# A change to a kernel

A Trainium2 kernel in raw Bass. Each change is traced through the code before it is run; then its result is given, and at the end why.

## The inputs

From the reference program:

~~~python
kernel_name = 'mk_xattn_seq_d2_seqx_r4_a7b5fe'
~~~

The reference program's inputs, by name, type and shape:

~~~text
x: float32 [16, 128, 512]
ctx_2048: float32 [16, 128, 512]
mask_1x1xSxS2_fc1: float32 [1, 1, 128, 128]
mask_Bx1xSxS2_ff1: float32 [16, 1, 128, 128]
mask_BxS2_bf1: bool [16, 128]
L0_xattn_ln1_s: float32 [512]
L0_xattn_ln1_b: float32 [512]
L0_xattn_w_qkv: float32 [512, 1536]
L0_xattn_b_qkv: float32 [1536]
L0_xattn_w_ao: float32 [512, 512]
L0_xattn_b_ao: float32 [512]
L0_xattn_ln2_s: float32 [512]
L0_xattn_ln2_b: float32 [512]
L0_xattn_w_q: float32 [512, 512]
L0_xattn_b_q: float32 [512]
L0_xattn_w_kv: float32 [512, 1024]
L0_xattn_b_kv: float32 [1024]
L0_xattn_w_co: float32 [512, 512]
L0_xattn_b_co: float32 [512]
L0_xattn_ln3_s: float32 [512]
L0_xattn_ln3_b: float32 [512]
L0_xattn_w1: float32 [512, 2048]
L0_xattn_b1: float32 [2048]
L0_xattn_w2: float32 [2048, 512]
L0_xattn_b2: float32 [512]
L1_xattn_Wq: float32 [512, 512]
L1_xattn_Wk: float32 [512, 512]
L1_xattn_Wv: float32 [512, 512]
L1_xattn_Wo: float32 [512, 512]
L1_xattn_ln_gamma: float32 [512]
L1_xattn_ln_beta: float32 [512]
L1_xattn_gate: float32 [1]
~~~

## The kernel

This version passes the check below. Parts that the changes do not touch are left out, as marked.

~~~python
from collections import namedtuple
from contextlib import ExitStack
import concourse.bass as bass
from concourse import mybir
NB, T, H = 16, 128, 512
NH, HD = 16, 32
KC = H // 128
GB = 2
GT = GB * T
NG = NB // GB
FF = 4 * H
NPAIR = FF // 256
# ... lines 13 to 17 left out
A, B, D = 0, 1, 2
# ... lines 19 to 31 left out
Step = namedtuple("Step", "phase b prev ends units fill weight ahead")
# ... lines 33 to 38 left out
def attention_steps(phase):
    steps = []
    for b in range(NB):
        odd, q = b % 2, b // 2
        fill, units = None, [None] * 3
# ... lines 44 to 59 left out
        if b < 12 or (phase == A and b < 14):
            units = [(phase, q + 1, 3 * odd + i) for i in range(3)]
        elif phase == A:
            units = [(B, 0, 3 * odd + i) for i in range(3)]
        elif b < 14:
            units = [(phase, 7, (0, 4)[odd]), (phase, 7, (1, 5)[odd]), None]
        elif phase == B:
            units = [None, (phase, 7, (2, 3)[odd]), None]
        else:
            units = [(phase, 7, (2, 3)[odd]), None, None]
        weight = None if phase == D or (phase == B and b >= 14) else (b // 4 + (4, 8)[phase], b % 4)
        steps.append(Step(phase, b, b > 0 or phase == B, b > 1 or phase == B, units, fill, weight, None))
    return steps
STEPS = [attention_steps(p) for p in (A, B, D)]
for _p in (A, B, D):
    _next = STEPS[_p][1:] + (STEPS[B][:1] if _p == A else [])
    STEPS[_p] = [s._replace(ahead=n.fill) for s, n in zip(STEPS[_p], _next)] + STEPS[_p][len(_next):]
FILLS = ([ln_fill(0, 0, 0), ln_fill(0, 1, 1)] + [s.fill for p in (A, B) for s in STEPS[p] if s.fill]
         + [mlp_fill(q) for q in range(1, NG)] + [ln_fill(3, 0, 1), raw_fill(D, 0, 0), ln_fill(3, 1, 1)]
         + [s.fill for s in STEPS[D] if s.fill])
BEFORE = dict(zip(FILLS[1:], FILLS))
STEP_FILLS = ({s.fill for p in (A, B, D) for s in STEPS[p] if s.fill} | {ln_fill(3, 1, 1)}) - {FILLS[2]}
CHUNKS = [(u, c) for u in (2, 0, 1, 3) for c in range(KC)]
CHUNKS += [_s.weight for _s in STEPS[A] + STEPS[B] if _s.weight]
# ... lines 84 to 101 left out
for _s in STEPS[A] + STEPS[B]:
# ... lines 103 to 113 left out
for _p in (A, B, D):
    if _p == D:
        _ORDER += [(D, 0, n) for n in range(6)]
    _ORDER += [u for s in STEPS[_p] for u in s.units if u]
HALF_COUNT = {u: n + 1 for n, u in enumerate(_ORDER)}
PLACE = {u: n for p in (A, B, D) for s in STEPS[p] for n, u in enumerate(s.units) if u}
# ... lines 120 to 130 left out
def build(nc, x, enc, mask_a, mask_b, mask_d, weights, columns, rows, gate, ident_in, out):
# ... lines 132 to 134 left out
    with ExitStack() as ctx:
# ... lines 136 to 168 left out
        ps = ctx.enter_context(nc.psum_tensor("psum", [128, 8, 512], f32))
        S_BANK, F_BANK, T_BANK, U_BANK = 0, 2, 4, 6
        spread = nc.dram_tensor("row_sums_spread", (4, KC * T), f32, kind="Internal").ap()
        xs = [x] + [nc.dram_tensor(f"stream{n}", (NB * T, H), f32, kind="Internal").ap() for n in (1, 2, 3)] + [out]
# ... lines 173 to 200 left out
        s_rc = sem("row_sums_out")
# ... lines 202 to 209 left out
        s_th = sem("tanh")
        s_wlod = sem("w_lo_by_dve")
        s_stat = sem("ln_statistics")
        s_xhat = sem("normalised")
        s_fhi = sem("fill_hi")
        s_rlo = sem("raw_fill_lo")
        s_mba = sem("mask_bias_of_a")
        s_mb = sem("mask_bias_made")
        s_mb2 = sem("mask_bias_inf")
        s_masked = sem("masked")
        s_max = sem("row_max")
        s_rt = sem("row_sum_inverse")
        s_rq = sem("last_row_sum_inverse")
        s_scaled = sem("last_rows_scaled")
        s_cx = sem("ctx_normalised")
        s_ptd = sem("probT_by_dve")
        s_clo = sem("ctx_lo")
        s_v = sem("v_out")
        s_x = sem("stream_updated")
        s_in = sem("tanh_argument")
        s_gy = sem("gelu_twice")
        s_ghi = sem("gelu_hi")
        s_glo = sem("gelu_lo")
        s_power = sem("minus_half_set")
        s_rstd0 = sem("ln_rstd_of_first_tile")
        s_wlo = sem("w_lo")
        s_rstd = sem("ln_rstd")
        s_flo = sem("fill_lo")
        s_biased = sem("biased")
        s_resb = sem("residual_plus_bias")
        heads = lambda v: v.rearrange("p (h n) -> p h n", n=T)
        hidden_x, hidden_w = (v[:, :, :, :].rearrange("p g c n -> p (g c n)") for v in (qT, kT))
        hx = lambda n: hidden_x[:, 512 * (n % 4):512 * (n % 4) + 512]
        hw = lambda n: hidden_w[:, 512 * (n % 4):512 * (n % 4) + 512]
        slot_of = lambda unit: unit % SLOTS
# ... lines 245 to 251 stand in the diff
            return F_BANK if fill in STEP_FILLS else T_BANK
        def source(fill):
            if fill.ln is None:
                return enc if fill.phase == B else xs[3]
            return (x, xs[1], xs[2], enc)[fill.ln]
        def bias_row(name):
            return rows[ROW[name]:ROW[name] + 1, :].to_broadcast([128, H])
        def sp_program():
            def load_tiles(fill):
                was = BEFORE.get(fill)
                for t in range(GB):
                    if was:
                        if was.ln is None:
                            sp.wait_ge(s_fr, 2 * was.n + t + 1)
                        else:
                            sp.wait_ge(s_flo, 2 * was.n + t + 1)
                    dst = lnx[:, t, :]
                    src = source(fill)[bass.ds(fill.q * GT + t * T, T), :]
                    sp.dma_start(dst, src).then_inc((s_rawx if fill.ln is None else s_lnx)[t], 16)
            def load_chunk(chunk):
                buf, n = STAGE_OF[chunk]
                if n > 1:
                    was = STAGED[buf][n - 2]
                    if was in LO_COUNT_DVE:
                        sp.wait_ge(s_wlod, LO_COUNT_DVE[was])
                    else:
                        sp.wait_ge(s_wlo, LO_COUNT[was])
                sp.dma_start(raw[:, buf, :], weights[chunk[0], chunk[1], :, :]).then_inc(s_raw[buf], 16)
            def load_residual(slot, n, stream, row):
                if n > 0:
                    sp.wait_ge(s_store[slot], 16 * n)
                sp.dma_start(res[:, slot, :], xs[stream][bass.ds(row * T, T), :]).then_inc(s_res[slot], 16)
            def store_residual(slot, count, stream, row):
                sp.wait_ge(s_x, count)
                sp.dma_start(xs[stream][bass.ds(row * T, T), :], res[:, slot, :]).then_inc(s_store[slot], 16)
# ... lines 287 to 310 left out
            def step(st):
                g = item(st)
                if st.ends and g not in (2, 34):
                    store_stream(g - 3)
                if st.ends:
# ... lines 316 to 322 left out
                if st.prev:
# ... lines 324 to 347 left out
            for st in STEPS[A]:
# ... lines 349 to 353 left out
            for st in STEPS[B]:
# ... lines 355 to 394 left out
            load_tiles(STEPS[D][0].fill)
            for st in STEPS[D]:
# ... lines 397 to 404 left out
        def pe_program():
            def half_out(phase, q, n):
                name, half = HALVES[phase][n]
                if name != "v":
                    pe.wait_ge(s_qk, qk_count(phase, q, n))
                elif phase == D:
                    pe.wait_ge(s_va, 2 * q + half + 1)
                else:
                    pe.wait_ge(s_v, 16 * phase + 2 * q + half + 1)
            def project(phase, q, n, bank, parts=(0, 1)):
                name, half = HALVES[phase][n]
                unit = UNITS[phase][name]
                slot = slot_of(unit)
                buf = q % 2 if phase == A else int((name == "q") == (phase == B))
                if 0 in parts:
                    last = half if name == "v" else 1
                    if phase == A:
                        pe.wait_ge(s_flo, 2 * ln_fill(0, q, 0).n + last + 1)
                    elif phase == B and name != "q":
                        pe.wait_ge(s_rlo, 2 * raw_fill(B, q, 0).n + last + 1)
                    elif phase == B:
                        pe.wait_ge(s_flo, 2 * ln_fill(1, q, 0).n + last + 1)
                    elif name != "q":
                        pe.wait_ge(s_flo, 2 * ln_fill(3, q, 0).n + last + 1)
                    else:
                        pe.wait_ge(s_rlo, 2 * raw_fill(D, q, 0).n + last + 1)
                    if q == 0:
                        if (unit, KC - 1) in LO_COUNT_DVE:
                            pe.wait_ge(s_wlod, LO_COUNT_DVE[unit, KC - 1])
                        else:
                            pe.wait_ge(s_wlo, LO_COUNT[unit, KC - 1])
                        if unit == 1:
                            pe.wait_ge(s_wlod, LO_COUNT_DVE[1, 1])
                for part in parts:
                    if name == "v":
                        tok = slice(T * half, T * half + T)
                        for c in range(2 * part, 2 * part + 2):
                            for i, (a, w) in enumerate(((xhi, whi), (xhi, wlo), (xlo, whi))):
                                mm = pe.matmul(ps[:, bank, :], a[:, buf, c, tok], w[:, slot, c, :],
                                               start=c == 0 and i == 0, stop=c == KC - 1 and i == 2)
                    else:
                        o = slice(128 * (2 * half + part), 128 * (2 * half + part) + 128)
                        for c in range(KC):
                            for i, (w, a) in enumerate(((whi, xhi), (whi, xlo), (wlo, xhi))):
                                mm = pe.matmul(ps[:, bank, GT * part:GT * part + GT], w[:, slot, c, o], a[:, buf, c, :],
                                               start=c == 0 and i == 0, stop=c == KC - 1 and i == 2)
                if 1 in parts:
                    mm.then_inc(s_half, 1)
            def scores(g, before):
                phase, q, half, gp = g // 16, (g % 16) // 2, g % 2, (g // 2) % 2
                pe.wait_ge(s_qk, 32 * phase + 4 * q + 4)
                if g % 16 or phase == B:
                    pe.wait_ge(s_masked, 2 * g)
                if before:
                    fill_out(before)
                if g == 32:
                    pe.wait_ge(s_x, 48)
                tk = slice(T * half, T * half + T)
                for c in range(KC):
                    for j in range(4):
                        r = slice(32 * j, 32 * j + 32)
                        mm = pe.matmul(ps[:, S_BANK + j, T * c:T * c + T], qT[r, gp, c, tk], kT[r, gp, c, tk],
                                       start=True, stop=True)
                mm.then_inc(s_scores, 1)
            def fill_out(fill):
                if fill.ln is None:
                    pe.wait_ge(s_rlo, 2 * fill.n + 2)
                else:
                    pe.wait_ge(s_y, fill.n + 1)
            def transpose_prob(g, c, before):
                bank = T_BANK + c % 2
                if g == 47:
                    pe.wait_ge(s_scaled, c + 1)
                else:
                    pe.wait_ge(s_exp, 4 * g + c + 1)
                if c >= 2:
                    if c % 2 == 0:
                        pe.wait_ge(s_pta, 2 * g + 1)
                    else:
                        pe.wait_ge(s_ptd, 2 * g + 1)
                elif before:
                    fill_out(before)
                else:
                    pe.wait_ge(s_cx, 2 * (g - 1) + c + 1)
                for j in range(4):
                    s = T * (4 * c + j)
                    mm = pe.transpose(ps[:, bank, T * j:T * j + T], prob[:, g % 2, s:s + T], ident[:, :])
# ... lines 492 to 499 stand in the diff
                    pe.wait_ge(s_x, g - 1 if g < 32 else g + 15)
                pe.transpose(ps[0:NH, row_sum_bank(g), 0:T], rtotal[:, g % 2, :], ident[:, :]).then_inc(s_r, 1)
            def row_sums_out(g):
                pe.wait_ge(s_rc, g + 1)
            def times_v(g):
                phase, q, gp, half = g // 16, (g % 16) // 2, (g // 2) % 2, g % 2
                pe.wait_ge(s_pta, 2 * g + 2)
                pe.wait_ge(s_ptd, 2 * g + 2)
                if phase == D:
                    pe.wait_ge(s_va, 2 * q + half + 1)
                else:
                    pe.wait_ge(s_v, 16 * phase + 2 * q + half + 1)
                for c in range(KC):
                    for j in range(4):
                        h = 4 * c + j
                        mm = pe.matmul(ps[32 * j:32 * j + 32, T_BANK + c // 2, T * c:T * c + T], vv[:, gp, half, h * HD:h * HD + HD],
                                       prob[:, g % 2, T * h:T * h + T], start=True, stop=True)
                    mm.then_inc(s_pv, 1)
            def fill_transpose(fill, before):
                if fill == ln_fill(3, 1, 1):
                    pe.wait_ge(s_x, 32 + 2 * (NG - 1))
                elif fill in STEP_FILLS:
                    pe.wait_ge(s_masked, 2 * before + 2)
                elif isinstance(before, Fill):
                    fill_out(before)
                elif before is not None:
                    pe.wait_ge(s_cx, 2 * before + 2)
                for t in range(GB):
                    if fill.ln is None:
                        pe.wait_ge(s_rawx[t], 16 * (fill.n + 1))
                    else:
                        pe.wait_ge(s_xhat, 2 * fill.n + t + 1)
                    for c in range(KC):
                        mm = pe.transpose(ps[:, fill_bank(fill) + t, 128 * c:128 * c + 128], lnx[:, t, 128 * c:128 * c + 128], ident[:, :])
                    mm.then_inc(s_fr if fill.ln is None else s_ft, 1)
            def project_out(g):
                slot = slot_of(UNITS[g // 16]["o"])
                if g % 16 == 0:
                    pe.wait_ge(s_wlo, LO_COUNT[UNITS[g // 16]["o"], KC - 1])
# ... lines 539 to 547 left out
            def w1(p, halves=(0, 1)):
                g, jp = divmod(p, NPAIR)
                unit, bank, gp = W1_UNIT[jp // 2], U_BANK + hidden_bank(p), (g + 1) % 2
# ... lines 551 to 563 left out
                if 1 in halves:
                    mm.then_inc(s_h, 1)
            def w2(p):
                g, j = divmod(p, NPAIR)
                unit, gb = W2_UNIT[j // 2], gelu_buffer(p)
                slot = slot_of(unit)
                pe.wait_ge(s_glo, p + 1)
                if g == 0 and j % 2 == 0:
                    pe.wait_ge(s_wlo, LO_COUNT[unit, KC - 1])
                for t in range(GB):
                    acc = 2 * (1 - g % 2) + t
                    if j == 0:
                        if g == 0:
                            pe.wait_ge(s_masked, 64)
                        elif g > 1:
                            pe.wait_ge(s_x, 32 + 2 * (g - 2) + t + 1)
                    n = 0
                    for e in range(2):
                        tok = slice(GT * e + T * t, GT * e + T * t + T)
                        for a, w in ((chi, whi), (chi, wlo), (clo, whi)):
                            mm = pe.matmul(ps[:, acc, :], a[:, gb, tok], w[:, slot, 2 * (j % 2) + e, :],
                                           start=j == 0 and n == 0, stop=j == NPAIR - 1 and n == 5)
                            n += 1
                mm.then_inc(s_w2, 1)
            def w1_bank_free(p):
                if p == 0:
                    half_out(B, 7, 4)
                elif p < 5:
                    pe.wait_ge(s_hx, p)
                elif p == 5:
                    pe.wait_ge(s_x, 32)
                else:
                    pe.wait_ge(s_hx, p - 1)
            def step(i, st):
                phase, b = st.phase, st.b
# ... lines 599 to 604 stand in the diff
                    scores(g, ln_fill(3, 1, 1))
                else:
                    scores(g, was.fill if was and was.fill in STEP_FILLS else None)
# ... lines 608 to 614 stand in the diff
                if st.prev:
                    row_sums(g - 1)
                    transpose_prob(g - 1, 0, {1: FILLS[2], 33: raw_fill(D, 0, 0)}.get(g))
# ... lines 618 to 625 stand in the diff
                    transpose_prob(g - 1, 2, None)
# ... lines 627 to 633 stand in the diff
                    half_out(*st.units[1])
                    project_out(g - 2)
            def last_steps_of_b():
                for b in (14, 15):
                    g, unit = 16 + b, (B, 7, b - 12)
                    times_v(g - 2)
                    scores(g, mlp_fill(0) if b == 14 else None)
                    w1_bank_free(2 * b - 28)
                    w1(2 * b - 28)
                    row_sums(g - 1)
                    transpose_prob(g - 1, 0, None)
                    transpose_prob(g - 1, 1, None)
                    row_sums_out(g - 1)
                    project(*unit, U_BANK + 1)
                    transpose_prob(g - 1, 2, None)
                    transpose_prob(g - 1, 3, None)
                    w1_bank_free(2 * b - 27)
                    w1(2 * b - 27)
                    half_out(*unit)
                    project_out(g - 2)
                times_v(30)
                w2(0)
                row_sums(31)
                transpose_prob(31, 0, None)
                transpose_prob(31, 1, None)
                row_sums_out(31)
                project_out(30)
                transpose_prob(31, 2, None)
                transpose_prob(31, 3, None)
                w1_bank_free(4)
                w1(4)
                times_v(31)
                w2(1)
                project_out(31)
# ... lines 668 to 678 stand in the diff
                row_sums_out(45)
                project_out(44)
                times_v(45)
                scores(47, None)
                half_out(D, 7, 2)
                project(D, 7, 3, U_BANK)
                row_sums(46)
                transpose_prob(46, 0, None)
                transpose_prob(46, 1, None)
                row_sums_out(46)
                project_out(45)
                transpose_prob(46, 2, None)
                transpose_prob(46, 3, None)
                times_v(46)
                transpose_prob(47, 0, None)
                transpose_prob(47, 1, None)
                half_out(D, 7, 3)
                project_out(46)
                transpose_prob(47, 2, None)
                transpose_prob(47, 3, None)
                times_v(47)
                project_out(47)
            def warm_up(times):
                for k in range(times):
                    pe.transpose(ps[:, U_BANK + 1, 128 * (k % 4):128 * (k % 4) + 128], ident[:, :], ident[:, :])
            def first_values():
                def product(t, a, w, c, first, last):
                    return pe.matmul(ps[:, U_BANK + t, :], a[:, 0, c, T * t:T * t + T], w[:, 2, c, :], start=first, stop=last)
                for t in range(GB):
                    pe.wait_ge(s_fhi, t + 1)
                    for c in range(KC):
                        if t == 0:
                            pe.wait_ge(s_whi, HI_COUNT[2, c])
                        product(t, xhi, whi, c, c == 0, False)
                for c in range(KC):
# ... lines 714 to 730 left out
            half_out(A, 0, 4)
            project(A, 0, 0, U_BANK)
            half_out(A, 0, 5)
            project(A, 0, 1, U_BANK + 1)
            fill_transpose(FILLS[1], FILLS[0])
            half_out(A, 0, 0)
            project(A, 0, 2, U_BANK)
            half_out(A, 0, 1)
            project(A, 0, 3, U_BANK + 1)
            for phase in (A, B):
                for i, st in enumerate(STEPS[phase]):
                    if phase == A and i == 0:
                        half_out(A, 0, 2)
                        half_out(A, 0, 3)
# ... lines 745 to 764 left out
            project(D, 0, 0, U_BANK)
            w2(NG * NPAIR - 1)
            pe.wait_ge(s_hx, NG * NPAIR)
            project(D, 0, 1, U_BANK + 1)
            fill_transpose(ln_fill(3, 1, 1), None)
            for n in range(2, 6):
                half_out(D, 0, n - 2)
                project(D, 0, n, U_BANK + n % 2)
            half_out(D, 0, 4)
            half_out(D, 0, 5)
            for i, st in enumerate(STEPS[D]):
# ... lines 776 to 778 left out
        def act_program():
# ... lines 780 to 800 left out
            def qk_out(phase, q, n):
                name, half = HALVES[phase][n]
                gp, bank = q % 2, U_BANK + unit_bank(phase, q, n)
# ... lines 804 to 818 left out
            def v_out(q, n):
                half = HALVES[D][n][1]
                bank = U_BANK + unit_bank(D, q, n)
                turn = 16 + q
                act.wait_ge(s_half, half_count(D, q, n))
                act.wait_ge(s_pv, 4 * (2 * (turn - 2) + half + 1))
                act.activation(vv[:, q % 2, half, :], ps[:, bank, :], ACT.Copy).then_inc(s_va, 1)
            def half_out(phase, q, n):
                if HALVES[phase][n][0] != "v":
                    qk_out(phase, q, n)
                elif phase == D:
                    v_out(q, n)
# ... lines 831 to 844 left out
            def row_sums_out(g):
                act.wait_ge(s_r, g + 1)
                if g:
                    act.wait_ge(s_rst, 16 * g)
                act.activation(rsumT[:, :], ps[0:NH, row_sum_bank(g), 0:T], ACT.Copy).then_inc(s_rc, 1)
# ... lines 850 to 876 left out
            def fill_hi(fill):
                for t in range(GB):
                    src = ps[:, fill_bank(fill) + t, :].rearrange("p (c n) -> p c n", c=KC)
                    act.wait_ge(s_fr, 2 * fill.n + t + 1)
                    if t == 0:
                        inputs_free(fill)
                    act.activation(xhi[:, fill.buf, :, T * t:T * t + T], src, ACT.Copy).then_inc(s_rhi, 1)
            def fill_out(fill):
                if fill.ln is None:
                    fill_hi(fill)
                else:
                    fill_scale(fill)
            def tanh(p):
                act.wait_ge(s_in, p + 1)
                act.activation(hw(p), hw(p), ACT.Tanh, scale=GELU_A * GELU_C).then_inc(s_th, 1)
            def hidden_out(p):
                jp, bank = p % NPAIR, U_BANK + hidden_bank(p)
                act.wait_ge(s_h, p + 1)
                if p == 0:
                    act.wait_ge(s_scores, 30)
                elif p == 2:
                    act.wait_ge(s_scores, 32)
                elif p >= 4:
                    act.wait_ge(s_gy, p - 3)
                for e in range(2):
                    col = COL["b1"] + 2 * jp + e
                    ins = act.activation(hx(p)[:, GT * e:GT * e + GT], ps[:, bank, GT * e:GT * e + GT], ACT.Identity,
                                         bias=cols[:, col:col + 1])
                ins.then_inc(s_hx, 1)
                act.wait_ge(s_hx, p + 1)
                if p >= 4:
                    act.wait_ge(s_glo, p - 3)
                act.activation(hw(p), hx(p), ACT.Square).then_inc(s_sq, 1)
            def step(st):
                g = item(st)
                if st.ends:
                    context_hi(g - 2, 0)
                    context_hi(g - 2, 1)
                if st.ends:
                    row_sums_out(g - 1)
                half_out(*st.units[0])
                if st.prev and not st.ends:
                    half_out(*st.units[1])
                    row_sums_out(g - 1)
                if st.prev:
# ... lines 922 to 936 stand in the diff
                if g == 1:
                    split(STEPS[A][0].weight)
                if st.weight and g:
                    split(st.weight)
            def last_steps_of_b():
                for b in (14, 15):
                    g = 16 + b
                    context_hi(g - 2, 0)
                    context_hi(g - 2, 1)
                    for chunk in LATE[b][:3]:
                        split(chunk)
                    row_sums_out(g - 1)
                    prob_out(g - 1, 0)
                    hidden_out(2 * b - 28)
                    exps(g, 0)
                    prob_out(g - 1, 2)
                    exps(g, 1)
                    hidden_out(2 * b - 27)
                    exps(g, 2)
                    exps(g, 3)
                    split(LATE[b][3])
                    tanh(b - 14)
                context_hi(30, 0)
                context_hi(30, 1)
                for chunk in LATE[NB][:2]:
                    split(chunk)
                row_sums_out(31)
                prob_out(31, 0)
                tanh(2)
                split(LATE[NB][2])
                prob_out(31, 2)
                split(LATE[NB][3])
                hidden_out(4)
                context_hi(31, 0)
                context_hi(31, 1)
            def last_steps_of_d():
                context_hi(44, 0)
                context_hi(44, 1)
                row_sums_out(45)
# ... lines 976 to 979 left out
                half_out(D, 7, 2)
# ... lines 981 to 984 left out
                row_sums_out(46)
                prob_out(46, 0)
                exps(47, 0)
                half_out(D, 7, 3)
# ... lines 989 to 991 left out
                exps(47, 2)
                context_hi(46, 1)
                exps(47, 3)
                prob_out(47, 0)
                prob_out(47, 2)
                context_hi(47, 0)
                context_hi(47, 1)
            act.wait_ge(s_power, 1)
            act.activation(gatec[:, 1:2], power[:, 0:1], ACT.Tanh).then_inc(s_table, 1)
            act.wait_ge(s_first, 32)
            for c in range(KC):
                split((2, c))
            act.wait_ge(s_ft, 2)
            for c in range(KC):
                cs = slice(128 * c, 128 * c + 128)
                ins = act.activation(lnx[:, 1, cs], ps[:, T_BANK + 1, cs], ACT.Identity,
                                     bias=cols[:, COL["ln1_b"] + c:COL["ln1_b"] + c + 1],
                                     scale=cols[:, COL["ln1_s"] + c:COL["ln1_s"] + c + 1])
            ins.then_inc(s_y, 1)
            for u in (0, 1):
                whole = prob[:, u, :].rearrange("p (c n) -> p c n", c=KC)
                act.wait_ge(s_start[u], 16)
                for c in range(KC):
                    act.activation(whi[:, u, c, :], whole[:, c, :], ACT.Copy).then_inc(s_whi, 1)
            half_out(A, 0, 0)
            half_out(A, 0, 1)
            fill_scale(FILLS[1])
            half_out(A, 0, 2)
            half_out(A, 0, 3)
            for c in range(KC):
                split((3, c))
            act.wait_ge(s_const, 48)
            act.wait_ge(s_table, 1)
            act.activation(gatec[:, 1:2], gatec[:, 0:1], ACT.Tanh).then_inc(s_tanh, 1)
            for phase in (A, B):
                for st in STEPS[phase]:
# ... lines 1028 to 1036 stand in the diff
                hidden_out(p)
                if jp == (5 if g == 0 else 4):
                    fill_scale(mlp_fill(g + 1) if g < NG - 1 else ln_fill(3, 0, 1))
                if (g, jp) == (0, 6):
                    for c in range(KC):
                        split((15, c))
                if g == NG - 1 and jp in LAST_SPLITS:
                    unit, c = LAST_SPLITS[jp]
                    split((unit, c))
                    split((unit, c + 1))
            fill_hi(raw_fill(D, 0, 0))
            tanh(NG * NPAIR - 1)
            half_out(D, 0, 0)
            half_out(D, 0, 1)
            fill_scale(ln_fill(3, 1, 1))
            for n in range(2, 6):
                half_out(D, 0, n)
            for c in range(KC):
                split((19, c))
            for st in STEPS[D]:
                if st.b < 14:
                    step(st)
            last_steps_of_d()
        def dve_program():
            def split(chunk):
                unit, c = chunk
                slot = slot_of(unit)
                buf, n = STAGE_OF[chunk]
                dve.wait_ge(s_whi, HI_COUNT[chunk])
                dve.tensor_tensor(wlo[:, slot, c, :], raw[:, buf, :], whi[:, slot, c, :].bitcast(f32),
                                  ALU.subtract).then_inc(s_wlod, 1)
            def statistics(fill):
                n = fill.n
                for t in range(GB):
                    dve.wait_ge(s_lnx[t], 16 * (n + 1))
                    if n:
# ... lines 1073 to 1168 left out
            def v_out(phase, q, n):
                name, half = HALVES[phase][n]
                if name != "v" or phase == D:
                    return
                bank = U_BANK + unit_bank(phase, q, n)
                turn = 8 * phase + q
                dve.wait_ge(s_half, half_count(phase, q, n))
                if turn >= 2:
                    dve.wait_ge(s_pv, 4 * (2 * (turn - 2) + half + 1))
                if phase == B and q == 0:
                    dve.wait_ge(s_row, 16)
                dve.tensor_tensor(vv[:, q % 2, half, :], ps[:, bank, :], brow[:, ROW_SLOT["AB"[phase] + "_v"], :],
                                  ALU.add).then_inc(s_v, 1)
            def stream(g):
                par = g % 2
                dve.wait_ge(s_o, g + 1)
                if g // 16 == D:
                    dve.wait_ge(s_res[par], 16 * (g // 2 + 1 + 8))
                    dve.scalar_tensor_tensor(res[:, par, :], ps[:, out_bank(g), :], gatec[:, 1:2], res[:, par, :],
                                             ALU.mult, ALU.add).then_inc(s_x, 1)
                else:
                    dve.wait_ge(s_resb, g + 1)
                    dve.tensor_tensor(res[:, par, :], ps[:, U_BANK + 1, :], res[:, par, :], ALU.add).then_inc(s_x, 1)
            def gelu_hi(p):
                dve.wait_ge(s_th, p + 1)
                dve.scalar_tensor_tensor(hw(p), hw(p), 1.0, hx(p), ALU.add, ALU.mult).then_inc(s_gy, 1)
                dve.wait_ge(s_gy, p + 1)
                if p == 3:
                    dve.wait_ge(s_o, 32)
                elif p in (1, 2):
                    dve.wait_ge(s_w2, p)
                elif p:
                    dve.wait_ge(s_w2, p - 1)
                dve.tensor_scalar(chi[:, gelu_buffer(p), :], hw(p), 0.5, None, ALU.mult).then_inc(s_ghi, 1)
            def gelu_lo(p):
                dve.wait_ge(s_ghi, p + 1)
                dve.scalar_tensor_tensor(clo[:, gelu_buffer(p), :], hw(p), 0.5, chi[:, gelu_buffer(p), :].bitcast(f32),
                                         ALU.mult, ALU.subtract).then_inc(s_glo, 1)
# ... lines 1207 to 1209 left out
            def mlp_out(g):
                for t in range(GB):
                    dve.wait_ge(s_w2, NPAIR * (g + 1))
                    dve.wait_ge(s_resb, 32 + 2 * g + t + 1)
                    dve.tensor_tensor(res[:, t, :], ps[:, 2 * (1 - g % 2) + t, :], res[:, t, :], ALU.add).then_inc(s_x, 1)
            def scale_rows(g, quarter):
                par = g % 2
                hs = slice(4 * quarter, 4 * quarter + 4)
                P = heads(prob[:, par, 512 * quarter:512 * quarter + 512])
                dve.wait_ge(s_exp, 4 * g + quarter + 1)
                if quarter == 0:
                    dve.wait_ge(s_r, g - 1)
                dve.reciprocal(rtotal[:, par, hs], total[:, par, hs]).then_inc(s_rq, 1)
                dve.wait_ge(s_rq, quarter + 1)
                dve.tensor_tensor(P, P, rtotal[:, par, hs].unsqueeze(2).to_broadcast([128, 4, T]), ALU.mult).then_inc(s_scaled, 1)
            def step(st):
                phase, b, g = st.phase, st.b, item(st)
                if st.ends:
                    context(g - 2, 0)
                    context(g - 2, 1)
                make_mask_bias(g)
                mask_scores(g, 0)
                if st.ends:
                    inverse_sums(g - 1)
                mask_scores(g, 1)
                if st.prev and not st.ends:
                    inverse_sums(g - 1)
                if st.ends:
                    context_lo(g - 2, 0)
                    context_lo(g - 2, 1)
                if st.prev:
                    prob_out(g - 1, 1)
                v_out(*st.units[0])
                row_max(g, 0)
                if st.fill and st.fill.ln is None:
                    fill_split(st.fill)
                row_max(g, 1)
                if st.fill and st.fill.ln is not None:
                    fill_split(st.fill)
# ... lines 1249 to 1259 stand in the diff
                for b in (14, 15):
                    g = 16 + b
                    context(g - 2, 0)
                    context(g - 2, 1)
                    make_mask_bias(g)
                    mask_scores(g, 0)
                    mask_scores(g, 1)
                    inverse_sums(g - 1)
                    context_lo(g - 2, 0)
                    context_lo(g - 2, 1)
                    prob_out(g - 1, 1)
                    row_max(g, 0)
                    row_max(g, 1)
                    prob_out(g - 1, 3)
                    v_out(B, 7, b - 12)
                    if b == 15:
                        gelu_hi(0)
                        gelu_lo(0)
                    tanh_argument(b - 14)
                    stream(g - 2)
                context(30, 0)
                context(30, 1)
                inverse_sums(31)
                context_lo(30, 0)
                context_lo(30, 1)
                prob_out(31, 1)
                tanh_argument(2)
                gelu_hi(1)
                gelu_lo(1)
                stream(30)
                prob_out(31, 3)
                tanh_argument(3)
                context(31, 0)
                context(31, 1)
                context_lo(31, 0)
# ... lines 1295 to 1302 stand in the diff
                make_mask_bias(46)
                mask_scores(46, 0)
                row_max(46, 0)
                mask_scores(46, 1)
                row_max(46, 1)
                inverse_sums(45)
                context_lo(44, 0)
                context_lo(44, 1)
                prob_out(45, 1)
                prob_out(45, 3)
                make_mask_bias(47)
                stream(44)
                context(45, 0)
                context(45, 1)
                mask_scores(47, 0)
                row_max(47, 0)
                mask_scores(47, 1)
                row_max(47, 1)
                inverse_sums(46)
                context_lo(45, 0)
                context_lo(45, 1)
                prob_out(46, 1)
                scale_rows(47, 0)
                stream(45)
                prob_out(46, 3)
                scale_rows(47, 1)
                context(46, 0)
                context(46, 1)
                context_lo(46, 0)
                context_lo(46, 1)
                prob_out(47, 1)
                scale_rows(47, 2)
                scale_rows(47, 3)
                stream(46)
                prob_out(47, 3)
                context_lo(47, 0)
                context_lo(47, 1)
                stream(47)
# ... lines 1341 to 1362 left out
            dve.wait_ge(s_y0, 1)
            first_hi(0)
            for c in range(KC):
                if c == 2:
                    dve.wait_ge(s_y, 1)
                    first_hi(1)
                dve.wait_ge(s_raw[c], 16)
                dve.wait_ge(s_whi, HI_COUNT[2, c])
                dve.tensor_tensor(wlo[:, 2, c, :], raw[:, c, :], whi[:, 2, c, :].bitcast(f32), ALU.subtract).then_inc(s_wlod, 1)
            whole = prob[:, 0, :].rearrange("p (c n) -> p c n", c=KC)
            for c in range(KC):
                dve.wait_ge(s_whi, HI_COUNT[0, c])
                dve.wait_ge(s_start[0], 16)
                dve.tensor_tensor(wlo[:, 0, c, :], whole[:, c, :], whi[:, 0, c, :].bitcast(f32), ALU.subtract).then_inc(s_wlod, 1)
            dve.wait_ge(s_avrow, 16)
            v_out(A, 0, 4)
            v_out(A, 0, 5)
            statistics(FILLS[1])
            normalise(FILLS[1])
            whole = prob[:, 1, :].rearrange("p (c n) -> p c n", c=KC)
            dve.wait_ge(s_start[1], 16)
            for c in range(2):
                dve.wait_ge(s_whi, HI_COUNT[1, c])
                dve.tensor_tensor(wlo[:, 1, c, :], whole[:, c, :], whi[:, 1, c, :].bitcast(f32), ALU.subtract).then_inc(s_wlod, 1)
            dve.wait_ge(s_const, 48)
            dve.tensor_scalar(mbias[:, 0, :], msk[:, 0, :], 1.0, 10000.0, ALU.subtract, ALU.mult).then_inc(s_mba, 1)
            fill_split(FILLS[1])
            statistics(FILLS[2])
            normalise(FILLS[2])
            dve.wait_ge(s_tanh, 1)
            dve.wait_ge(s_wlo, LO_COUNT[1, KC - 1])
            for phase in (A, B):
                for st in STEPS[phase]:
                    if phase == A or st.b < 14:
                        step(st)
# ... lines 1398 to 1405 stand in the diff
                if jp == (6 if g == 0 else 5):
                    gelu_lo(p - 1)
                    tanh_argument(p)
                else:
                    tanh_argument(p)
                    gelu_lo(p - 1)
                fill = mlp_fill(g + 1) if g < NG - 1 else ln_fill(3, 0, 1)
                if jp == 1:
                    mlp_out(g - 1)
                if jp == 2:
                    statistics(fill)
                if jp == 3:
                    normalise(fill)
                if jp == (5 if g == 0 else 4):
                    fill_split(fill)
                if g == NG - 1 and jp in LAST_SPLITS:
                    unit, c = LAST_SPLITS[jp]
                    split((unit, c))
                    split((unit, c + 1))
            gelu_hi(NG * NPAIR - 1)
            gelu_lo(NG * NPAIR - 1)
            fill_split(raw_fill(D, 0, 0))
            statistics(ln_fill(3, 1, 1))
            mlp_out(NG - 1)
            normalise(ln_fill(3, 1, 1))
            fill_split(ln_fill(3, 1, 1))
            for st in STEPS[D]:
                if st.b < 14:
                    step(st)
            last_steps_of_d()
        def pool_program():
            def split(chunk):
                unit, c = chunk
                slot = slot_of(unit)
                buf, n = STAGE_OF[chunk]
# ... lines 1441 to 1474 left out
            def step(st):
# ... lines 1476 to 1481 left out
                if st.ends and phase != D:
# ... lines 1483 to 1487 left out
                if g == 1:
                    split(STEPS[A][0].weight)
# ... lines 1490 to 1525 left out
            for phase in (A, B):
                for st in STEPS[phase]:
# ... lines 1528 to 1551 left out
            for st in STEPS[D]:
# ... lines 1553 to 1588 left out
~~~

## The check

Each version is built for the chip and then run in the instruction-level simulator with its race detector on. The run must end, and the outputs must be finite and agree with the reference within bounds. A version can fail by a data race, a semaphore race, a deadlock, NaN or inf, wrong values, a read of memory that it has not written, or a refusal by the build. The simulator fills memory that was never written with NaN and refuses most reads of bytes that still belong to an earlier tile. The race detector takes semaphore waits and drains, with what follows from them, as order. Queue order serves between TensorE's matmuls and transposes, except in the row-tile case below; on another engine it does not order a compute instruction's write after an earlier compute instruction's read, whatever the distance. It also counts as data races, when nothing orders them, two engines on one PSUM bank and 32-partition quadrant, reads included; two matmuls from different row tiles of one tiling mode into one bank and quadrant; and two Pool instructions in which different Q7 cores both read or both write the same 16 partitions, the cores being counted from each operand's start partition. A wait on an engine's compute instruction covers its earlier compute instructions. Most reads of SBUF or PSUM bytes last written under another tensor's name are refused, padding included.

## Change 1, to the kernel above

~~~diff
--- before.py
+++ after.py
@@ -245,7 +245,9 @@
         def item(st):
             return 16 * st.phase + st.b
         def row_sum_bank(g):
-            return U_BANK if g in (0, 32) else U_BANK + 1
+            return U_BANK if sums_late(g) else U_BANK + 1
+        def sums_late(g):
+            return g in (0, 28, 32, 44)
         def out_bank(g):
             return U_BANK if g == 47 else U_BANK + 1
         def fill_bank(fill):
@@ -492,8 +494,8 @@
                 mm.then_inc(s_tr, 1)
             def row_sums(g):
                 pe.wait_ge(s_rt, g + 1)
-                if g in (0, 32):
-                    half_out(g // 16, 1, 3)
+                if sums_late(g):
+                    half_out(*STEPS[g // 16][g % 16 + 1].units[0])
                 elif g in (1, 33):
                     half_out(g // 16, 1, 4)
                 else:
@@ -599,6 +601,7 @@
                 g = item(st)
                 steps = STEPS[phase]
                 was = steps[i - 1] if i else (STEPS[A][-1] if phase == B else None)
+                late = sums_late(g - 1)
                 if st.ends:
                     times_v(g - 2)
                 if g == 32:
@@ -608,7 +611,7 @@
                 if was and (was.units[2] or was.units[0]):
                     half_out(*(was.units[2] or was.units[0]))
                 project(*st.units[0], U_BANK)
-                if st.prev and not st.ends:
+                if late:
                     project(*st.units[1], U_BANK + 1)
                 if g == 0:
                     fill_transpose(st.fill, FILLS[1])
@@ -618,8 +621,8 @@
                     transpose_prob(g - 1, 1, {1: FILLS[2], 33: raw_fill(D, 0, 0)}.get(g))
                 if st.fill and g:
                     fill_transpose(st.fill, g)
-                if st.ends or not st.prev:
-                    if st.ends:
+                if not late:
+                    if st.prev:
                         row_sums_out(g - 1)
                     project(*st.units[1], U_BANK + 1)
                 if st.prev:
@@ -627,7 +630,7 @@
                     transpose_prob(g - 1, 3, None)
                 if st.units[2]:
                     half_out(*st.units[0])
-                    if st.prev and not st.ends:
+                    if late:
                         row_sums_out(g - 1)
                     project(*st.units[2], U_BANK)
                 if st.ends:
@@ -668,11 +671,11 @@
             def last_steps_of_d():
                 times_v(44)
                 scores(46, None)
+                row_sums_out(44)
+                project(D, 7, 2, U_BANK)
                 row_sums(45)
                 transpose_prob(45, 0, None)
                 transpose_prob(45, 1, None)
-                half_out(D, 7, 4)
-                project(D, 7, 2, U_BANK)
                 transpose_prob(45, 2, None)
                 transpose_prob(45, 3, None)
                 half_out(D, 7, 5)
@@ -922,15 +925,17 @@
                     prob_out(g - 1, 0)
                 if st.fill:
                     fill_out(st.fill)
-                if not st.prev:
+                if not st.prev or not st.units[2]:
                     half_out(*st.units[1])
                 exps(g, 0)
-                if st.ends:
+                if not st.prev:
+                    half_out(*st.units[2])
+                if st.ends and st.units[2]:
                     half_out(*st.units[1])
                 if st.prev:
                     prob_out(g - 1, 2)
                 exps(g, 1)
-                if st.units[2]:
+                if st.prev and st.units[2]:
                     half_out(*st.units[2])
                 exps(g, 2)
                 exps(g, 3)
@@ -1028,9 +1033,9 @@
                     if phase == A or st.b < 14:
                         step(st)
             last_steps_of_b()
+            tanh(3)
             split((13, 2))
             split((13, 3))
-            tanh(3)
             for p in range(5, NG * NPAIR):
                 g, jp = divmod(p, NPAIR)
                 tanh(p - 1)
@@ -1249,11 +1254,11 @@
                 if st.prev:
                     prob_out(g - 1, 3)
                 v_out(*st.units[1])
+                if st.units[2]:
+                    v_out(*st.units[2])
                 if st.ahead and st.ahead.ln is not None:
                     statistics(st.ahead)
                     normalise(st.ahead)
-                if st.units[2]:
-                    v_out(*st.units[2])
                 if st.ends:
                     stream(g - 2)
             def last_steps_of_b():
@@ -1295,8 +1300,10 @@
                 context_lo(31, 1)
                 gelu_hi(2)
                 gelu_lo(2)
+                stream(31)
+                gelu_hi(3)
+                gelu_lo(3)
                 tanh_argument(4)
-                stream(31)
             def last_steps_of_d():
                 context(44, 0)
                 context(44, 1)
@@ -1398,8 +1405,6 @@
             last_steps_of_b()
             statistics(mlp_fill(1))
             normalise(mlp_fill(1))
-            gelu_hi(3)
-            gelu_lo(3)
             for p in range(5, NG * NPAIR):
                 g, jp = divmod(p, NPAIR)
                 gelu_hi(p - 1)
~~~

### Trace

1. The hunks, in order.
 - `row_sum_bank` and `sums_late`: the row sums of items 28 and 44 move from PSUM bank 7 (`U_BANK + 1`) to bank 6 (`U_BANK`), joining 0 and 32.
 - PE `row_sums`: the late items wait for `half_out(*STEPS[g // 16][g % 16 + 1].units[0])`.
 - PE `step`: `late = sums_late(g - 1)` now decides whether `units[1]` is projected into bank 7 before `row_sums(g - 1)`, and where `row_sums_out` is waited.
 - PE `last_steps_of_d`: `project(D, 7, 2, U_BANK)` moves ahead of `row_sums(45)`, behind an added `row_sums_out(44)`; `half_out(D, 7, 4)` goes.
 - ACT `step`: `half_out` of `units[1]` and `units[2]` is placed differently around `exps`.
 - ACT: `tanh(3)` goes ahead of two splits.
 - DVE `step`: `v_out(units[2])` goes ahead of `statistics` and `normalise`.
 - DVE end of B: `stream(31)`, `gelu_hi(3)` and `gelu_lo(3)` go ahead of `tanh_argument(4)`; the later gelu calls are removed.

2. Units for the late items. Item 0 gives `STEPS[0][1].units[0]` = (A,1,3) and item 32 gives (D,1,3), both equal to the old `half_out(g // 16, 1, 3)`. Item 28 gives `STEPS[1][13]`: b = 13, odd = 1, branch `elif b < 14`, so the units are (B,7,4), (B,7,5), None. Item 44 gives (D,7,4), (D,7,5), None.

3. Is bank 6 read before its next writer when `units[2]` is None? In step 29 the block `if st.units[2]:` is skipped, so `row_sums_out(28)` is never waited on PE. The next user of the U banks is `w1(0)` in `last_steps_of_b`; its exact bank comes from `hidden_bank`, which is left out. Before it, `times_v(28)` waits `s_pta` for 58, raised by ACT's `prob_out(28, 2)`, which follows ACT's `row_sums_out(28)`. A wait on a compute instruction covers earlier compute instructions of its engine, so the read is ordered. For 44, PE has `row_sums_out(44)` before `project(D, 7, 2, U_BANK)`, and `row_sums(44)` has already waited for (D,7,4). Both close.

4. Who used bank 7 before the early projection of step 29? PE step 28 ends with `project_out(26)`, and `out_bank(26)` is 7. DVE reads it in `stream(26)`: `dve.tensor_tensor(res[:, par, :], ps[:, U_BANK + 1, :], ...)`, then `s_x` becomes 27. Before the change, step 29 ran `row_sums(28)` first, with `pe.wait_ge(s_x, g - 1 ...)`, that is `s_x >= 27`, and only then projected `units[1]`. That wait covered `stream(26)`.

 Now `late` is true for g = 29. PE issues `times_v(27)`, `scores(29)`, `half_out(B,7,0)`, `project(B,7,4,U_BANK)`, then `project(B,7,5,U_BANK + 1)`. The `s_x` wait stands in the else branch of `row_sums`, and item 28 no longer takes it.

5. Does another wait cover `stream(26)`? Each PE wait after `project_out(26)`:
 - `times_v(27)`: `s_pta` and `s_ptd` 56. DVE's `prob_out(27, 3)` is in step 28, ahead of `stream(g - 2)` = `stream(26)`, the last call of that step. The `s_v` count is older.
 - `scores(29)`: `s_masked` 58 comes from `mask_scores(28, ...)`, early in DVE step 28. `s_qk` 60 is older.
 - `fill_out` of step 28's fill: `s_y` comes from ACT, or `s_rlo`. DVE's `fill_split(st.fill)` precedes `stream(26)`.
 - `half_out(B,7,0)` and the input waits of `project`: ACT's drain of a unit projected in step 28, and the fill of q = 7.

 `mask_scores(29, 0)` and `context(27, 0)` do follow `stream(26)`, but PE does not wait for them before this projection. SP waits `s_x` for its store, but its subsequent loads feed none of these counts. Thus the PE write of bank 7 for (B,7,5) and the DVE read of bank 7 in `stream(26)` have no order. The Trainium skill's PSUM page also warns that the chip does not arbitrate TensorE and VectorE on one bank and quadrant. TensorE queue order says nothing about a DVE read. This does not close. Step 45 repeats it: `project(D,7,5,U_BANK + 1)` against `stream(42)`, where `row_sums(44)` no longer waits `s_x`.

6. Can `row_sums(28)` itself proceed? It waits `half_out(B,7,4)`. The DVE tail calls `v_out(B, 7, b - 12)` with n = 2, 3, so V is n = 2, 3 in phase B, and n = 4 is drained by ACT through `qk_out`. `STEPS[B][13].ends` is true, so ACT's step 29 runs `row_sums_out(28)`, waiting `s_r >= 29`, before `half_out(*st.units[0])`. The 29th `s_r` comes from `row_sums(28)`. PE waits for ACT's drain of (B,7,4), and ACT waits for PE's row sums. If n = 4 were V, DVE's `prob_out(28, 1)` ahead of `v_out(units[0])` would wait for a transpose behind the same `row_sums(28)`. Either way there is a cycle. Items 0 and 32 escape because steps 1 and 33 have `ends` false, and ACT drains `units[0]` first there.

7. Remaining places. In D the same cycle stands at step 45. DVE's earlier `v_out(units[2])` needs a projection that waits for `units[0]` and, when late, ACT's row-sum copy, so it closes. `stream(31)` needs `project_out(31)`, which PE issues after `w2(1)`; `gelu_lo(1)` stands earlier on DVE, so that closes. `gelu_hi(3)` needs ACT's `tanh(3)`, now ahead of the splits, and `tanh_argument(3)` is before both; its `s_o` 32 is met by `project_out(31)`. The gelu calls for 3 occur once.

8. Weighing. Two faults stand at item 29. The bank 7 overwrite is unordered on every schedule, because the missing edge does not depend on timing. Its instruction, `project(B,7,5,U_BANK + 1)`, comes ahead of `row_sums(28)`, where PE and ACT lock. `stream(26)` is also reachable before that lock, since it depends only on step 28. In program order the race is met first, and the deadlock would follow. A detector that reports accesses as they run gives a data race; one that reports only after the run would show the hang instead. The forecast is a data race on PSUM bank 7, with deadlock the close alternative.

Verdict before the run: it fails with a data race (chance of passing: 3 in 100).

### Result

The version failed with a data race.

~~~text
PsumBankConflict: PSUM bank conflict (core 0): DVE READ(psum) and the earlier PE WRITE(psum) both use PSUM bank 7, partitions 0-31, and nothing orders them: the earlier instruction is PE instruction #3826 and engine DVE is only synchronized with PE instructions through #3762.
Prior Instruction I-5763 :  PE Matmult out=[dt.float32@psum_set+3584:[[4096, 128], [1, 256]]] in=[dt.float32r@inputs_lo_set+1536:[[2048, 128], [1, 256]], dt.float32r@weights_hi_set+9472:[[16384, 128], [1, 128]]] start_tensor_calc=False stop_tensor_calc=False tile_size=(128, 128) tile_position=(0, 0) 
Current Instruction I-15641 : DVE TensorTensor wait:S[residual_plus_bias]>=27 out=[dt.float32@residual_set:[[1024, 128], [1, 512]]] in=[dt.float32@psum_set+3584:[[4096, 128], [1, 512]], dt.float32@residual_set:[[1024, 128], [1, 512]]] op=AluOpType.add  update:S[stream_updated]++1
~~~

## Trying a fix

Step 5 found this: PE #3826 belongs to `project(B,7,5,U_BANK + 1)`, and the DVE read waiting for `residual_plus_bias` 27 is `stream(26)`. A repair needs `s_x` 27 at item 29, 59 at 45. Step 6's cycle hides behind it, so ACT must drain `units[0]` before late sums.

~~~diff
--- before.py
+++ after.py
@@ -613,4 +613,6 @@
                 project(*st.units[0], U_BANK)
                 if late:
+                    if st.ends:
+                        pe.wait_ge(s_x, g - 2 if g < 32 else g + 14)
                     project(*st.units[1], U_BANK + 1)
                 if g == 0:
@@ -916,9 +918,10 @@
                     context_hi(g - 2, 0)
                     context_hi(g - 2, 1)
-                if st.ends:
+                if st.ends and not sums_late(g - 1):
                     row_sums_out(g - 1)
                 half_out(*st.units[0])
                 if st.prev and not st.ends:
                     half_out(*st.units[1])
+                if sums_late(g - 1):
                     row_sums_out(g - 1)
                 if st.prev:
~~~

The new PE wait puts `stream(26)` and `stream(42)` before the early bank 7 projections; both need only work issued by the previous step. ACT now drains `units[0]` before it waits for the late row sums, which breaks the cycle at items 29 and 45. Items 1 and 33 keep their order. The remaining risk is a left-out wait in `qk_out`, in SP's row-sum lines or in `hidden_bank`; `s_pta` 58 should cover bank 6 before `w1(0)`. Chance of passing: 86 in 100.

The patched version passed the check.

The run confirms that the two hunks together pass the check; it was not run on a chip, and neither hunk was tested alone, so the cycle of step 6 and its cure are argued from the code. The patch cures the race with a real edge, at item 45 too. It gives up the overlap of the early projection with `stream(26)` or `stream(42)`, and at items 29 and 45 ACT's row-sum copy now waits behind its drain of `units[0]`. The early projection and the move to bank 6 remain.

## Why change 1 failed

The check's rule decides: two engines on one PSUM bank and quadrant must be ordered, reads included. Before the change, item 28 took the else branch of `row_sums`, and its wait on `s_x` stood ahead of `project(*st.units[1], U_BANK + 1)`.

A chip is exposed too. The Trainium skill's PSUM page says that colliding accesses raise an error and corrupt data, and a projection that finishes first overwrites the output of `project_out(26)`.

The trace in hindsight. The forecast was right. Steps 4 and 5 decided it and hold: they named `stream(26)`, bank 7 and the lost wait for 27. A detail of step 3 is false: the next user of a U bank after `row_sums(28)` is `project_out(27)`, at the end of step 29, which writes bank 7 by `out_bank`, and not `w1(0)`. It does not touch bank 6, so the conclusion of step 3 stands.

The first result settles that the race is reported before any hang. No run shows the cycle of step 6, which rested partly on the left-out `HALVES` and argued both cases. In the patched version ACT runs `half_out(*st.units[0])` before `row_sums_out(g - 1)` for late items, so the ACT form of the cycle cannot arise. The twin race at step 45 was not reached in the failing run; the patched version waits there for `s_x` >= 59. Step 3 left the bank of `w1(0)` open because `hidden_bank` is left out, but the order it found holds for either bank.

To carry over. When a matmul group is moved ahead of another PE call, list the waits inside that call, and those dropped from its branches, that protected the PSUM bank. Check that the bank's last access on DVE or ACT, read or write, is still covered at the new place.
